# A change to a kernel

A Trainium2 kernel in Tile for eight cores. Each change is traced through the code before it is run; then its result is given, and at the end why.

## The inputs

From the reference program:

~~~python
kernel_name = 'mk_cond_seq_d2_seqx_r4_610567'
~~~

The reference program's inputs, by name, type and shape, before any split over the cores:

~~~text
x: bfloat16 [8, 256, 288]
cond_1152: bfloat16 [8, 288]
L0_cond_qkv_w: bfloat16 [288, 864]
L0_cond_qkv_b: bfloat16 [864]
L0_cond_proj_w: bfloat16 [288, 288]
L0_cond_proj_b: bfloat16 [288]
L0_cond_fc1_w: bfloat16 [288, 1152]
L0_cond_fc1_b: bfloat16 [1152]
L0_cond_fc2_w: bfloat16 [1152, 288]
L0_cond_fc2_b: bfloat16 [288]
L0_cond_ada_w: bfloat16 [288, 1728]
L0_cond_ada_b: bfloat16 [1728]
L1_cond_g1: bfloat16 [1]
L1_cond_g2: bfloat16 [1]
L1_cond_qkv_w: bfloat16 [864, 288]
L1_cond_qkv_b: bfloat16 [864]
L1_cond_qg: bfloat16 [1]
L1_cond_kg: bfloat16 [1]
L1_cond_proj_w: bfloat16 [288, 288]
L1_cond_proj_b: bfloat16 [288]
L1_cond_fc1_w: bfloat16 [1152, 288]
L1_cond_fc1_b: bfloat16 [1152]
L1_cond_fc2_w: bfloat16 [288, 1152]
L1_cond_fc2_b: bfloat16 [288]
L1_cond_ada_w: bfloat16 [1728, 288]
L1_cond_ada_b: bfloat16 [1728]
~~~

## The kernel

This version passes the check below. Lines that stand in the diff are not repeated here, as marked.

~~~python
import math
import concourse.tile as tile
import concourse.bass as bass
from concourse import mybir
from concourse.masks import make_identity
dt = mybir.dt
A = mybir.ActivationFunctionType
O = mybir.AluOpType
X = mybir.AxisListType.X
BF = dt.bfloat16
F32 = dt.float32
# ... lines 12 to 135 stand in the diff
                rs = tmp.tile([128, 1], F32, name="rs")
                if layer == 0:
                    V.bn_stats(st[:], xr[:, t, :])
                    V.bn_aggr(mv[:], st[:])
                    S.activation(rs[:], mv[:, 1:2], A.Ln, bias=epst[:])
                    S.activation(rs[:], rs[:], A.Exp, scale=-0.5)
                    V.tensor_scalar(xn[:, t, :], xr[:, t, :], mv[:, 0:1], rs[:], O.subtract, O.mult)
                else:
# ... lines 144 to 202 stand in the diff
            for i in range(8):
                T.transpose(pt[:, i].rearrange("p j d -> p (j d)"), grp(2, slice(0, 128), i), ident[:])
            V.tensor_copy(ve[:, :, :, 0:DH], pt[:, :, :, 0:DH])
            for ih in range(2):
                for q in range(2):
                    for jl in range(2):
                        for i in range(4):
# ... lines 210 to 268 stand in the diff
                sp = pb.tile([128, 2, 2, 256], F32, name="pb")
                for kt in range(2):
                    for j in range(2):
# ... lines 272 to 278 stand in the diff
                    for t in range(2):
                        for kt in range(2):
# ... lines 281 to 378 stand in the diff
~~~

## The check

Each version is built for the chip and then run in the instruction-level simulator with its race detector on. The run must end, and the outputs must be finite and agree with the reference within bounds. A version can fail by a data race, a semaphore race, a deadlock, NaN or inf, wrong values, a read of memory that it has not written, or a refusal by the build. The simulator fills memory that was never written with NaN and refuses most reads of bytes that still belong to an earlier tile. Tile gives a tile its slot at its first write; tiles of one tag take their slots in the order in which the code first writes them, while other ready work may be reordered; a deadlock over slots is found when the kernel is built.

## Change 1, to the kernel above

~~~diff
--- before.py
+++ after.py
@@ -12,124 +12,144 @@
 D = 288
 H = 16
 DH = 18
+GROUPS = [list(range(8))]
 def input_shard_spec():
     b = ("core_a", "core_b", "hbm")
-    return {"x": (b, None, None), "cond_1152": (b, None)}
+    return {
+        "x": (b, None, None),
+        "L1_cond_qkv_w": (b, None),
+        "L1_cond_proj_w": (b, None),
+        "L1_cond_ada_w": (b, None),
+        "L1_cond_ada_b": (b,),
+    }
+def view(base, *dims):
+    return bass.AP(tensor=base.tensor, offset=base.offset, ap=[list(base.ap[0])] + [list(d) for d in dims])
 def kernel(tc, ins, outs):
     nc = tc.nc
     V, S, T, G = nc.vector, nc.scalar, nc.tensor, nc.gpsimd
+    KC = (96, 96, 97)
     with tc.sbuf_pool(name="cst", bufs=1) as cst, \
          tc.sbuf_pool(name="wts", bufs=1) as wts, \
          tc.sbuf_pool(name="act", bufs=1) as act, \
          tc.sbuf_pool(name="tmp", bufs=3) as tmp, \
+         tc.tile_pool(name="drm", bufs=1, space=bass.MemoryType.DRAM) as drm, \
          tc.psum_pool(name="pb", bufs=2) as pb, \
          tc.psum_pool(name="pm", bufs=2) as pm, \
          tc.psum_pool(name="pv", bufs=2) as pv:
         xbf = act.tile([128, 2, D], BF, name="xbf")
-        nc.sync.dma_start(out=xbf[:], in_=ins["x"][0].rearrange("(t p) d -> p t d", p=128))
-        cT = cst.tile([96, 3], BF, name="cT")
-        nc.sync.dma_start(out=cT[:], in_=ins["cond_1152"][0].rearrange("(c p) -> p c", p=96))
-        def kxn(name, src, bias, n, eng=nc.sync, split=None, pad=0):
-            w = wts.tile([97, 3, n + pad], BF, name=name)
-            if pad:
-                G.memset(w[:, :, n:n + pad], 0.0)
-            v = src.rearrange("(c p) d -> p c d", p=96)
-            for lo, hi in (split or [(0, n)]):
-                eng.dma_start(out=w[0:96, :, lo:hi], in_=v[:, :, lo:hi])
-            eng.dma_start(out=w[96:97, 2, 0:n], in_=bias[:].unsqueeze(0))
-            return w
-        ada0 = kxn("ada0", ins["L0_cond_ada_w"], ins["L0_cond_ada_b"], 6 * D, nc.sync, [(0, 2 * D), (2 * D, 6 * D)])
-        wqkv0 = kxn("wqkv0", ins["L0_cond_qkv_w"], ins["L0_cond_qkv_b"], 3 * D, nc.scalar, pad=16)
+        xv = ins["x"][0].rearrange("(m b f u) d -> b m f (u d)", m=8, b=2, f=8)
+        for b in range(2):
+            nc.sync.dma_start(out=xbf[64 * b:64 * b + 64].rearrange("p u d -> p (u d)"), in_=xv[b])
+        call = cst.tile([8, D], BF, name="call")
+        nc.sync.dma_start(out=call[:], in_=ins["cond_1152"][:, :])
+        dpid = V.partition_id()
+        def rows96(t, src, lo=0, hi=None, eng=nc.sync):
+            eng.dma_start(out=t[0:96, :, lo:hi], in_=src.rearrange("(c p) d -> p c d", p=96)[:, :, lo:hi])
+        def row(dst, src, eng=nc.sync):
+            eng.dma_start(out=dst, in_=src[:].unsqueeze(0))
+        wqkv0 = wts.tile([97, 3, 3 * D + 16], BF, name="wqkv0")
+        G.memset(wqkv0[:, :, 3 * D:], 0.0)
+        rows96(wqkv0, ins["L0_cond_qkv_w"], 0, 3 * D, nc.scalar)
+        ada0 = wts.tile([97, 3, 6 * D], BF, name="ada0")
+        rows96(ada0, ins["L0_cond_ada_w"], 0, 2 * D)
+        row(wqkv0[96:97, 2, 0:3 * D], ins["L0_cond_qkv_b"], nc.scalar)
+        row(ada0[96:97, 2, :], ins["L0_cond_ada_b"])
+        sq_ = wts.tile([108, D], BF, name="sq_")
+        nc.sync.dma_start(out=sq_[:], in_=ins["L1_cond_qkv_w"][:, :])
+        sp_ = wts.tile([36, D], BF, name="sp_")
+        nc.sync.dma_start(out=sp_[:], in_=ins["L1_cond_proj_w"][:, :])
+        sa_ = wts.tile([108, 2, D], BF, name="sa_")
+        nc.sync.dma_start(out=sa_[:], in_=ins["L1_cond_ada_w"].rearrange("(c p) d -> p c d", p=108))
+        pid = nc.sync.partition_id()
+        s1_ = wts.tile([128, 2, D], BF, name="s1_")
+        nc.sync.dma_start(out=s1_[:, 0, :], in_=ins["L1_cond_fc1_w"][bass.ds(pid * 128, 128), :])
+        nc.sync.dma_start(out=s1_[:, 1, :], in_=ins["L1_cond_fc1_w"][1024:1152, :])
+        s2_ = wts.tile([96, 3, 2, 128], BF, name="s2_")
+        f2v = ins["L1_cond_fc2_w"].rearrange("(c p) d -> p c d", p=96)
+        nc.sync.dma_start(out=s2_[:, :, 0, :], in_=f2v[:, :, bass.ds(pid * 128, 128)])
+        nc.sync.dma_start(out=s2_[:, :, 1, :], in_=f2v[:, :, 1024:1152])
+        aT1 = wts.tile([97, 3, 216], BF, name="aT1")
+        row(aT1[96:97, 2, :], ins["L1_cond_ada_b"])
         wp0 = wts.tile([72, 4, D], BF, name="wp0")
-        nc.sync.dma_start(out=wp0[:], in_=ins["L0_cond_proj_w"].rearrange("(c p) d -> p c d", p=72))
+        wpv = ins["L0_cond_proj_w"].rearrange("(g f u d) n -> u g f d n", g=2, f=4, u=2)
+        for c in range(4):
+            nc.sync.dma_start(out=wp0[:, c, :], in_=wpv[c // 2, c % 2])
         bp0 = wts.tile([1, D], BF, name="bp0")
-        nc.sync.dma_start(out=bp0[:], in_=ins["L0_cond_proj_b"][:].unsqueeze(0))
-        w10 = kxn("w10", ins["L0_cond_fc1_w"], ins["L0_cond_fc1_b"], 4 * D)
+        row(bp0[:], ins["L0_cond_proj_b"])
+        rows96(ada0, ins["L0_cond_ada_w"], 2 * D, 6 * D)
+        w10 = wts.tile([97, 3, 4 * D], BF, name="w10")
+        rows96(w10, ins["L0_cond_fc1_w"], 0, 4 * D)
+        row(w10[96:97, 2, :], ins["L0_cond_fc1_b"])
         w20 = wts.tile([128, 9, D], BF, name="w20")
         nc.sync.dma_start(out=w20[:], in_=ins["L0_cond_fc2_w"].rearrange("(c p) d -> p c d", p=128))
         b20 = wts.tile([1, D], BF, name="b20")
-        nc.sync.dma_start(out=b20[:], in_=ins["L0_cond_fc2_b"][:].unsqueeze(0))
-        def rows(name, src, n):
-            k = n // 128 if n % 128 == 0 else None
-            p = 128 if k else 96
-            w = wts.tile([p, n // p, src.shape[1]], BF, name=name)
-            nc.sync.dma_start(out=w[:], in_=src.rearrange("(c p) d -> p c d", p=p))
-            return w
-        rada1 = rows("rada1", ins["L1_cond_ada_w"], 6 * D)
-        rqkv1 = rows("rqkv1", ins["L1_cond_qkv_w"], 3 * D)
-        rp1 = rows("rp1", ins["L1_cond_proj_w"], D)
-        r11 = rows("r11", ins["L1_cond_fc1_w"], 4 * D)
-        r21 = rows("r21", ins["L1_cond_fc2_w"], D)
-        def kxn_t(name, bias, n, pad=0):
-            w = wts.tile([97, 3, n + pad], BF, name=name)
-            if pad:
-                G.memset(w[:, :, n:n + pad], 0.0)
-            nc.sync.dma_start(out=w[96:97, 2, 0:n], in_=bias[:].unsqueeze(0))
-            return w
-        ada1 = kxn_t("ada1", ins["L1_cond_ada_b"], 6 * D)
-        wqkv1 = kxn_t("wqkv1", ins["L1_cond_qkv_b"], 3 * D, 16)
-        wp1 = kxn_t("wp1", ins["L1_cond_proj_b"], D)
-        w11 = kxn_t("w11", ins["L1_cond_fc1_b"], 4 * D)
-        w21 = wts.tile([128, 9, D], BF, name="w21")
+        row(b20[:], ins["L0_cond_fc2_b"])
+        NR = 272
+        wA = wts.tile([97, 8, 3, NR], BF, name="wA")
+        for lo, n, nm in ((0, 108, "qkv"), (108, 128, "fc1"), (236, 36, "proj")):
+            nc.sync.dma_start(out=wA[96:97, :, 2, lo:lo + n],
+                              in_=ins["L1_cond_%s_b" % nm][0:8 * n].rearrange("(o r n) -> o r n", o=1, r=8))
+        w18 = wts.tile([97, 3, 128], BF, name="w18")
+        row(w18[96:97, 2, :], ins["L1_cond_fc1_b"][1024:1152])
+        w2A = wts.tile([128, 8, D], BF, name="w2A")
+        w28 = wts.tile([128, D], BF, name="w28")
         b21 = wts.tile([1, D], BF, name="b21")
-        nc.sync.dma_start(out=b21[:], in_=ins["L1_cond_fc2_b"][:].unsqueeze(0))
+        row(b21[:], ins["L1_cond_fc2_b"])
         gv = cst.tile([128, 4], BF, name="gv")
         for i, n in enumerate(("g1", "g2", "qg", "kg")):
             nc.sync.dma_start(out=gv[:, i:i + 1], in_=ins["L1_cond_" + n][:].unsqueeze(0).to_broadcast([128, 1]))
         S.preload_act_table_set("natural_log_exp_and_others")
         ident = cst.tile([128, 128], BF, name="ident")
         make_identity(nc, ident[:])
-        mask = cst.tile([128, 128], BF, name="mask")
-        i8 = cst.tile([128, 8], F32, name="i8")
-        V.tensor_reduce(i8[:], ident[:].rearrange("p (k m) -> p m k", m=8), X, O.add)
-        V.tensor_copy(mask[:].rearrange("p (h m) -> p h m", m=8), i8[:].unsqueeze(1).to_broadcast([128, H, 8]))
         epst = cst.tile([128, 1], F32, name="epst")
         V.memset(epst[:], 1e-6)
-        ones = cst.tile([1, 128], BF, name="ones")
+        ln256 = cst.tile([128, 1], F32, name="ln256")
+        V.memset(ln256[:], 0.5 * math.log(65536.0))
+        ones = cst.tile([96, 128], BF, name="ones")
         V.memset(ones[:], 1.0)
-        sel = cst.tile([128, 8, 32], BF, name="sel")
+        sel = cst.tile([128, 4, 16], BF, name="sel")
         V.memset(sel[:], 0.0)
-        selT = cst.tile([32, 8, 128], BF, name="selT")
         for j in range(4):
-            b = sel[32 * j:32 * j + DH, 0, j:j + 1]
-            V.memset(bass.AP(tensor=b.tensor, offset=b.offset, ap=[list(b.ap[0]), [36, 8]]), 1.0)
-        for i in range(8):
-            pt = pm.tile([32, 128], BF, name="pm")
-            T.transpose(pt[:], sel[:, i, :], ident[:])
-            V.tensor_copy(selT[:, i, :], pt[:])
-        e = cst.tile([96, 3], F32, name="e")
-        S.activation(e[:], cT[:], A.Exp, scale=-1.0)
+            V.memset(view(sel[32 * j:32 * j + DH, 0, j:j + 1], [20, 4]), 1.0)
+        selT = cst.tile([16, 4, 128], BF, name="selT")
+        oh = cst.tile([128, H, 8], BF, name="oh")
+        nb = cst.tile([128, 128], BF, name="nb")
+        for j in range(4):
+            r = slice(32 * j, 32 * j + 32)
+            G.tensor_copy(oh[r], ident[r, 32 * j:32 * j + 8].unsqueeze(1).to_broadcast([32, H, 8]))
+        G.tensor_scalar(nb[:], oh[:].rearrange("p a m -> p (a m)"), -1.0, 1e30, O.add, O.mult)
+        perm = cst.tile([128, 4, 128], BF, name="perm")
+        for j in range(4):
+            for r in range(4):
+                s = j ^ r
+                G.tensor_copy(view(perm[:, j, 64 * (s & 1) + 8 * (s >> 1):][:, 0:1], [16, 4], [1, 8]),
+                              view(ident[:, 8 * r:8 * r + 1], [32, 4], [1, 8]))
+        pt = pm.tile([96, 3, 8], BF, name="pm")
+        for c in range(3):
+            T.transpose(pt[:, c, :], call[:, 96 * c:96 * c + 96], ident[0:8, 0:8])
+        e = cst.tile([96, 3, 8], F32, name="e")
+        S.activation(e[:], pt[:], A.Exp, scale=-1.0)
         V.tensor_scalar(e[:], e[:], 1.0, None, O.add)
         V.reciprocal(e[:], e[:])
+        scA = cst.tile([97, 3, 8], BF, name="scA")
+        V.memset(scA[96:97], 1.0)
+        V.tensor_tensor(scA[0:96], pt[:], e[:], O.mult)
         sc = cst.tile([97, 3], BF, name="sc")
-        V.memset(sc[96:97, :], 1.0)
-        V.tensor_tensor(sc[0:96, :], cT[:], e[:], O.mult)
+        V.tensor_copy(sc[:].unsqueeze(2), scA[:, :, bass.ds(dpid, 1)])
         def ada_cols(w, mts, out):
             p = pm.tile([96, 18], F32, name="pm")
             for mt in mts:
                 for c in range(3):
-                    k = 97 if c == 2 else 96
-                    T.matmul(p[:, mt:mt + 1], lhsT=w[0:k, c, mt * 96:(mt + 1) * 96], rhs=sc[0:k, c:c + 1],
+                    T.matmul(p[:, mt:mt + 1], lhsT=w[0:KC[c], c, mt * 96:(mt + 1) * 96], rhs=sc[0:KC[c], c:c + 1],
                              start=(c == 0), stop=(c == 2))
             V.tensor_copy(out[:, mts[0]:mts[-1] + 1], p[:, mts[0]:mts[-1] + 1])
-        def gate_bc(w, mt, out, tanh):
-            p = pm.tile([128, D], F32, name="pm")
-            for c in range(3):
-                k = 97 if c == 2 else 96
-                T.matmul(p[:], lhsT=sc[0:k, c:c + 1].to_broadcast([k, 128]), rhs=w[0:k, c, mt * 96:mt * 96 + D],
-                         start=(c == 0), stop=(c == 2))
-            if tanh:
-                t = tmp.tile([128, D], F32, name="gt")
-                S.activation(t[:], p[:], A.Exp, scale=2.0)
-                V.tensor_scalar(t[:], t[:], 1.0, None, O.add)
-                V.reciprocal(t[:], t[:])
-                V.tensor_scalar(out[:], t[:], -2.0, 1.0, O.mult, O.add)
-            else:
-                V.tensor_copy(out[:], p[:])
         xr = act.tile([128, 2, D], F32, name="xr")
         V.tensor_copy(xr[:], xbf[:])
         def normed_T(layer, onep, shift):
             xn = tmp.tile([128, 2, D], BF, name="xn")
+            hT = tmp.tile([97, 3, 256], BF, name="hT")
+            V.memset(hT[96:97, 2, :], 1.0)
+            pt = pm.tile([96, 3, 256], BF, name="pm")
             for t in range(2):
                 st = tmp.tile([128, 6], F32, name="st")
                 mv = tmp.tile([128, 2], F32, name="mv")
@@ -144,59 +164,59 @@
                     sq = tmp.tile([128, D], F32, name="sq")
                     S.activation(sq[:], xr[:, t, :], A.Square, accum_out=rs[:])
                     V.tensor_scalar(rs[:], rs[:], 1e-24, None, O.max)
-                    S.activation(rs[:], rs[:], A.Ln)
-                    S.activation(rs[:], rs[:], A.Exp, scale=-0.5)
+                    S.activation(rs[:], rs[:], A.Ln, scale=65536.0)
+                    S.activation(rs[:], rs[:], A.Exp, scale=-0.5, bias=ln256[:])
                     V.tensor_scalar(xn[:, t, :], xr[:, t, :], rs[:], None, O.mult)
-            hT = tmp.tile([97, 3, 256], BF, name="hT")
-            V.memset(hT[96:97, 2, :], 1.0)
-            pt = pm.tile([96, 3, 256], BF, name="pm")
-            for t in range(2):
                 for c in range(3):
                     T.transpose(pt[:, c, t * 128:(t + 1) * 128], xn[:, t, c * 96:(c + 1) * 96], ident[:])
             for c in range(3):
-                V.tensor_scalar(hT[0:96, c, :], pt[:, c, :], onep[:, c:c + 1], shift[:, c:c + 1], O.mult, O.add)
+                if c == 1:
+                    S.activation(hT[0:96, c, :], pt[:, c, :], A.Identity, scale=onep[:, c:c + 1], bias=shift[:, c:c + 1])
+                else:
+                    V.tensor_scalar(hT[0:96, c, :], pt[:, c, :], onep[:, c:c + 1], shift[:, c:c + 1], O.mult, O.add)
             return hT
-        def proj_heads(p, hT, wqkv, col0, a):
-            for c in range(3):
-                k = 97 if c == 2 else 96
-                for j in range(4):
-                    o = col0 + (4 * a + j) * DH
-                    T.matmul(p[32 * j:32 * j + 32, :], lhsT=wqkv[0:k, c, o:o + 32], rhs=hT[0:k, c, :],
-                             start=(c == 0), stop=(c == 2))
-        def attn0(hT, wqkv, wp, g1):
-            qkv = act.tile([128, 3, H, 64], BF, name="qkv0")
+        def attn0(hT, wp, bp):
+            qkv = act.tile([128, 3, 4, 4, 64], BF, name="qkv0")
             n = 0
             for s in (1, 0, 2):
-                p = pb.tile([128, 4, 256], F32, name="pb")
+                p = pb.tile([128, 4, 4, 64], F32, name="pb")
                 for a in range(4):
-                    proj_heads(p[:, a, :], hT, wqkv, s * D, a)
-                dst = qkv[:, s].rearrange("p (a jj) t -> p a jj t", jj=4)
-                for j in range(4):
-                    for jj in range(4):
-                        o, i = dst[32 * j:32 * j + 32, :, jj, :], p[32 * jj:32 * jj + 32, :, 64 * j:64 * j + 64]
+                    for c in range(3):
+                        for jj in range(4):
+                            o = s * D + (4 * a + jj) * DH
+                            rhs = view(hT[0:KC[c], c, 64 * jj:64 * jj + 1], [-128 if jj & 2 else 128, 2],
+                                       [-64 if jj & 1 else 64, 2], [1, 64])
+                            T.matmul(p[32 * jj:32 * jj + 32, a], lhsT=wqkv0[0:KC[c], c, o:o + 32], rhs=rhs,
+                                     start=(c == 0), stop=(c == 2))
+                for r in range(4):
+                    w = {0: 128, 2: 64}.get(r, 32)
+                    for q in range(0, 128, w):
+                        q2 = 32 * ((q // 32) ^ r)
+                        o, i = qkv[q:q + w, s, :, r, :], p[q2:q2 + w, :, r, :]
                         if n % 2:
                             S.copy(o, i)
                         else:
                             V.tensor_copy(o, i)
                         n += 1
-            def grp(s, rows, i):
-                b = qkv[rows, s, 0, i:i + 1]
-                return bass.AP(tensor=b.tensor, offset=b.offset, ap=[list(b.ap[0]), [8, 128]])
+            def grp(s, rows, f):
+                return view(qkv[rows, s, 0, 0, f:f + 1], [8, 128])
             o = [pv.tile([128, 16, DH + 1], F32, name="pv") for _ in range(2)]
             pes = {}
             for ih in range(2):
                 sp = [pb.tile([128, 2, 4, 128], F32, name="pb") for _ in range(2)]
+                for j in range(4):
+                    r = slice(32 * j, 32 * j + 8)
+                    T.matmul(sp[j // 2][:, j % 2], lhsT=oh[r].rearrange("p a m -> p (a m)"),
+                             rhs=nb[r].unsqueeze(1).to_broadcast([8, 4, 128]), start=True, stop=False)
                 for i in range(4):
                     for j in range(4):
                         r = slice(32 * j, 32 * j + DH)
                         T.matmul(sp[j // 2][:, j % 2, i, :], lhsT=grp(1, r, 4 * ih + i), rhs=grp(0, r, 4 * ih + i),
-                                 start=True, stop=True)
+                                 start=False, stop=(i == 3))
                 for q in range(2):
-                    pe = tmp.tile([128, 8, 128], BF, name="pe")
+                    pe = tmp.tile([128, 8, 128], BF, name="pe", bufs=4)
                     S.activation(pe[:], sp[q][:].rearrange("p a i c -> p (a i) c"), A.Exp, scale=DH ** -0.5)
-                    pn = tmp.tile([128, 8, 128], BF, name="pn", bufs=4)
-                    V.scalar_tensor_tensor(pn[:], pe[:], 3e38, mask[:].unsqueeze(1).to_broadcast([128, 8, 128]), O.min, O.mult)
-                    pes[ih, q] = pn
+                    pes[ih, q] = pe
             ve = act.tile([128, 8, 4, DH + 1], BF, name="ve")
             V.memset(ve[:, :, :, DH:DH + 1], 1.0)
             pt = pm.tile([128, 8, 4, 32], BF, name="pm")
@@ -210,59 +230,62 @@
                             T.matmul(o[q][:, jl * 8 + ih * 4 + i, :], lhsT=pes[ih, q][:, jl * 4 + i, :],
                                      rhs=ve[:, 4 * ih + i, 2 * q + jl, :], start=True, stop=True)
             at = tmp.tile([128, 2, 2, 8, DH], BF, name="at")
-            for q in range(2):
-                rc = tmp.tile([128, H, 1], F32, name="rc")
-                V.reciprocal(rc[:], o[q][:, :, DH:DH + 1])
-                V.tensor_tensor(at[:, q].rearrange("p a i d -> p (a i) d"), o[q][:, :, 0:DH], rc[:].to_broadcast([128, H, DH]), O.mult)
-            aT = tmp.tile([72, 2, 2, H, 4, 4], BF, name="aT0")
-            pt = pm.tile([72, 2, 4, 128], BF, name="pm")
-            for j in range(4):
-                for hf in range(2):
-                    T.transpose(pt[:, hf, j, :], at[:, j // 2, j % 2, 4 * hf:4 * hf + 4, :].rearrange("p i d -> p (i d)"), ident[:])
-            for hf in range(2):
-                for ml in range(2):
-                    src = pt[:, hf].rearrange("p j (h mh ml) -> p h j mh ml", mh=4, ml=2)[:, :, :, :, ml]
-                    V.tensor_copy(aT[:, hf, ml], src)
+            for u in range(2):
+                rc = tmp.tile([128, 2, 8, 1], F32, name="rc")
+                ou = o[u][:].rearrange("p (b f) d -> p b f d", b=2)
+                V.reciprocal(rc[:], ou[:, :, :, DH:DH + 1])
+                V.tensor_tensor(at[:, :, u], ou[:, :, :, 0:DH], rc[:].to_broadcast([128, 2, 8, DH]), O.mult)
+            aT = tmp.tile([72, 4, 256], BF, name="aT0")
+            pt = pm.tile([72, 4, 256], BF, name="pm")
+            for b in range(2):
+                for c in range(4):
+                    T.transpose(pt[:, c, 128 * b:128 * b + 128],
+                                at[:, b, c // 2, 4 * (c % 2):4 * (c % 2) + 4, :].rearrange("p f d -> p (f d)"),
+                                perm[:, 2 * (c // 2) + b, :])
+                (V.tensor_copy if b else S.copy)(aT[:, :, 128 * b:128 * b + 128], pt[:, :, 128 * b:128 * b + 128])
             for t in range(2):
                 p = pv.tile([128, D], F32, name="pv")
                 for c in range(4):
-                    T.matmul(p[:], lhsT=aT[:, c % 2, c // 2, 8 * t:8 * t + 8].rearrange("p h j m -> p (h j m)"), rhs=wp[:, c, :],
-                             start=(c == 0), stop=False)
-                T.matmul(p[:], lhsT=ones[:], rhs=bp0[:], start=False, stop=True)
-                u = tmp.tile([128, D], F32, name="u")
-                V.tensor_tensor(u[:], p[:], g1[:], O.mult)
-                V.tensor_tensor(xr[:, t, :], xr[:, t, :], u[:], O.add)
-        def attn1(hT, wqkv, wp, g1):
+                    T.matmul(p[:], lhsT=aT[:, c, t * 128:(t + 1) * 128], rhs=wp[:, c, :], start=(c == 0), stop=False)
+                T.matmul(p[:], lhsT=ones[0:1, :], rhs=bp[:], start=False, stop=True)
+                V.tensor_tensor(xr[:, t, :], xr[:, t, :], p[:], O.add)
+        def attn1(hT, wp):
             qk = act.tile([128, 4, 2, 256], BF, name="qk")
-            for g in range(4):
-                p = pm.tile([128, 2, 256], F32, name="pm")
-                for s in range(2):
-                    proj_heads(p[:, s, :], hT, wqkv, s * D, g)
-                V.tensor_copy(qk[:, g], p[:])
+            sq = act.tile([128, 4, 2, 256], BF, name="sqk")
             v = act.tile([128, 2, H, DH + 1], BF, name="v1")
             V.memset(v[:, :, :, DH:DH + 1], 1.0)
+            for hf in range(2):
+                for g in (2 * hf, 2 * hf + 1):
+                    p = pm.tile([128, 2, 256], F32, name="pm")
+                    for s in range(2):
+                        for c in range(3):
+                            for j in range(4):
+                                o = s * D + (4 * g + j) * DH
+                                T.matmul(p[32 * j:32 * j + 32, s, :], lhsT=wA[0:KC[c], o // 108, c, o % 108:o % 108 + 32],
+                                         rhs=hT[0:KC[c], c, :], start=(c == 0), stop=(c == 2))
+                    S.copy(qk[:, g], p[:])
+                    V.tensor_tensor(sq[:, g], qk[:, g], qk[:, g], O.mult)
+                p = pm.tile([16, 256], F32, name="pm")
+                for i in range(4):
+                    T.matmul(p[:], lhsT=sel[:, i, :], rhs=sq[:, 2 * hf + i // 2, i % 2, :], start=(i == 0), stop=(i == 3))
+                rn = tmp.tile([16, 256], F32, name="rn")
+                rnb = tmp.tile([16, 256], BF, name="rnb")
+                V.tensor_scalar(rn[:], p[:], 1e-24, None, O.max)
+                S.activation(rn[:], rn[:], A.Ln, scale=65536.0)
+                S.activation(rnb[:], rn[:], A.Exp, scale=-0.5, bias=ln256[0:16, :])
+                for g in (2 * hf, 2 * hf + 1):
+                    p = pm.tile([128, 2, 256], F32, name="pm")
+                    for s in range(2):
+                        T.matmul(p[:, s, :], lhsT=selT[:, 2 * (g % 2) + s, :], rhs=rnb[:], start=True, stop=True)
+                    V.tensor_tensor(qk[:, g], qk[:, g], p[:], O.mult)
             for t in range(2):
                 p = pv.tile([128, D], F32, name="pv")
-                for c in range(3):
-                    k = 97 if c == 2 else 96
-                    T.matmul(p[:], lhsT=hT[0:k, c, t * 128:(t + 1) * 128], rhs=wqkv[0:k, c, 2 * D:3 * D],
-                             start=(c == 0), stop=(c == 2))
-                S.copy(v[:, t, :, 0:DH], p[:].rearrange("p (h d) -> p h d", h=H))
-            sq = act.tile([128, 4, 2, 256], BF, name="sqk")
-            V.tensor_tensor(sq[:], qk[:], qk[:], O.mult)
-            p = pm.tile([32, 256], F32, name="pm")
-            for i in range(8):
-                T.matmul(p[:], lhsT=sel[:, i, :], rhs=sq[:, i // 2, i % 2, :], start=(i == 0), stop=(i == 7))
-            rn = act.tile([32, 256], F32, name="rn")
-            rnb = act.tile([32, 256], BF, name="rnb")
-            V.tensor_scalar(rn[:], p[:], 1e-24, None, O.max)
-            S.activation(rn[:], rn[:], A.Ln, scale=65536.0)
-            S.activation(rnb[:], rn[:], A.Exp, scale=-0.5, bias=ln256[0:32, :])
-            for g in range(4):
-                p = pm.tile([128, 2, 256], F32, name="pm")
-                for s in range(2):
-                    T.matmul(p[:, s, :], lhsT=selT[:, 2 * g + s, :], rhs=rnb[:], start=True, stop=True)
-                V.tensor_tensor(qk[:, g], qk[:, g], p[:], O.mult)
+                for o in (576, 648, 756):
+                    n = 108 - o % 108
+                    for c in range(3):
+                        T.matmul(p[:, o - 576:o - 576 + n], lhsT=hT[0:KC[c], c, t * 128:(t + 1) * 128],
+                                 rhs=wA[0:KC[c], o // 108, c, o % 108:108], start=(c == 0), stop=(c == 2))
+                V.tensor_copy(v[:, t, :, 0:DH], p[:].rearrange("p (h d) -> p h d", h=H))
             o = [pv.tile([128, H, DH + 1], F32, name="pv") for _ in range(2)]
             for hp in range(8):
                 g, j0 = hp // 2, 2 * (hp % 2)
@@ -272,7 +295,7 @@
                         r = slice(32 * (j0 + j), 32 * (j0 + j) + DH)
                         T.matmul(sp[:, j, kt, :], lhsT=qk[r, g, 1, kt * 128:(kt + 1) * 128], rhs=qk[r, g, 0, :],
                                  start=True, stop=True)
-                pe = tmp.tile([128, 2, 2, 256], BF, name="pe")
+                pe = tmp.tile([128, 2, 2, 256], BF, name="pe1")
                 S.activation(pe[:], sp[:], A.Exp, scale=gs[:, 2:3])
                 for j in range(2):
                     h = 2 * hp + j
@@ -281,98 +304,155 @@
                             T.matmul(o[t][:, h, :], lhsT=pe[:, j, kt, t * 128:(t + 1) * 128], rhs=v[:, kt, h, :],
                                      start=(kt == 0), stop=(kt == 1))
             at = tmp.tile([128, 2, H, DH], BF, name="at")
+            aT = tmp.tile([97, 3, 256], BF, name="aT")
+            V.memset(aT[96:97, 2, :], 1.0)
+            pt = pm.tile([96, 3, 256], BF, name="pm")
             for t in range(2):
                 rc = tmp.tile([128, H, 1], F32, name="rc")
                 V.reciprocal(rc[:], o[t][:, :, DH:DH + 1])
                 V.tensor_tensor(at[:, t], o[t][:, :, 0:DH], rc[:].to_broadcast([128, H, DH]), O.mult)
-            aT = tmp.tile([97, 3, 256], BF, name="aT")
-            V.memset(aT[96:97, 2, :], 1.0)
-            pt = pm.tile([96, 3, 256], BF, name="pm")
-            for t in range(2):
                 for c in range(3):
                     T.transpose(pt[:, c, t * 128:(t + 1) * 128],
                                 at[:, t].rearrange("p h d -> p (h d)")[:, c * 96:(c + 1) * 96], ident[:])
-            V.tensor_copy(aT[0:96], pt[:])
+                (V.tensor_copy if t else S.copy)(aT[0:96, :, 128 * t:128 * t + 128], pt[:, :, 128 * t:128 * t + 128])
             for t in range(2):
                 p = pv.tile([128, D], F32, name="pv")
                 for c in range(3):
-                    k = 97 if c == 2 else 96
-                    T.matmul(p[:], lhsT=aT[0:k, c, t * 128:(t + 1) * 128], rhs=wp[0:k, c, :],
+                    T.matmul(p[:], lhsT=aT[0:KC[c], c, t * 128:(t + 1) * 128], rhs=wp[0:KC[c], :, c, :],
                              start=(c == 0), stop=(c == 2))
-                u = tmp.tile([128, D], F32, name="u")
-                V.tensor_tensor(u[:], p[:], g1[:], O.mult)
-                V.tensor_tensor(xr[:, t, :], xr[:, t, :], u[:], O.add)
-        def layer(L, ada, wqkv, wp, w1, w2, b2):
-            acol = act.tile([96, 18], F32, name="acol%d" % L)
-            ada_cols(ada, range(0, 6), acol)
-            onep = act.tile([96, 6], F32, name="onep%d" % L)
-            V.tensor_scalar(onep[:, 0:3], acol[:, 3:6], 1.0, None, O.add)
-            if L:
-                V.tensor_scalar(onep[:, 0:3], onep[:, 0:3], gs[0:96, 0:1], None, O.mult)
-            hT = normed_T(L, onep[:, 0:3], acol[:, 0:3])
-            ada_cols(ada, range(9, 15), acol)
-            V.tensor_scalar(onep[:, 3:6], acol[:, 12:15], 1.0, None, O.add)
-            if L:
-                V.tensor_scalar(onep[:, 3:6], onep[:, 3:6], gs[0:96, 1:2], None, O.mult)
-            g1 = act.tile([128, D], F32, name="g1_%d" % L)
-            gate_bc(ada, 6, g1, L == 1)
-            g2 = act.tile([128, D], F32, name="g2_%d" % L)
-            gate_bc(ada, 15, g2, L == 1)
-            (attn1 if L else attn0)(hT, wqkv, wp, g1)
-            hT = normed_T(L, onep[:, 3:6], acol[:, 9:12])
-            m = act.tile([128, 9, 256], BF, name="m%d" % L)
+                V.tensor_tensor(xr[:, t, :], xr[:, t, :], p[:], O.add)
+        def mlp(hT, w1, w2, b2, func, out):
+            m = act.tile([128, 9, 256], BF, name="m")
+            po = [pv.tile([128, D], F32, name="pv") for _ in range(2)]
             for q in range(3):
                 n = 4 if q < 2 else 1
                 p = pb.tile([128, 4, 256], F32, name="pb")
                 for i in range(n):
-                    mt = 4 * q + i
                     for c in range(3):
-                        k = 97 if c == 2 else 96
-                        T.matmul(p[:, i, :], lhsT=w1[0:k, c, mt * 128:(mt + 1) * 128], rhs=hT[0:k, c, :],
-                                 start=(c == 0), stop=(c == 2))
-                S.activation(m[:, 4 * q:4 * q + n, :], p[:, 0:n, :], A.Gelu_apprx_tanh if L else A.Gelu)
-            if L == 0:
-                S.preload_act_table_set("natural_log_exp_and_others")
-            for t in range(2):
-                p = pv.tile([128, D], F32, name="pv")
+                        T.matmul(p[:, i, :], lhsT=w1(4 * q + i, c), rhs=hT[0:KC[c], c, :], start=(c == 0), stop=(c == 2))
+                S.activation(m[:, 4 * q:4 * q + n, :], p[:, 0:n, :], func)
+            for t in range(2):
                 for c in range(9):
-                    T.matmul(p[:], lhsT=m[:, c, t * 128:(t + 1) * 128], rhs=w2[:, c, :], start=(c == 0), stop=False)
-                T.matmul(p[:], lhsT=ones[:], rhs=b2[:], start=False, stop=True)
-                u = tmp.tile([128, D], F32, name="u")
-                V.tensor_tensor(u[:], p[:], g2[:], O.mult)
-                if L == 0:
-                    V.tensor_tensor(xr[:, t, :], xr[:, t, :], u[:], O.add)
-                else:
-                    V.tensor_tensor(xo[:, t, :], xr[:, t, :], u[:], O.add)
+                    T.matmul(po[t][:], lhsT=m[:, c, t * 128:(t + 1) * 128], rhs=w2(c), start=(c == 0), stop=False)
+                T.matmul(po[t][:], lhsT=ones[0:1, :], rhs=b2[:], start=False, stop=True)
+                V.tensor_tensor(out[:, t, :], xr[:, t, :], po[t][:], O.add)
+        acol0 = act.tile([96, 18], F32, name="acol0")
+        onep0 = act.tile([96, 6], F32, name="onep0")
+        ada_cols(ada0, range(0, 6), acol0)
+        V.tensor_scalar(onep0[:, 0:3], acol0[:, 3:6], 1.0, None, O.add)
+        hT = normed_T(0, onep0[:, 0:3], acol0[:, 0:3])
+        g0 = [act.tile([128, D], BF, name="g0_%d" % i) for i in range(2)]
+        wp0g = wts.tile([72, 4, D], BF, name="wp0g")
+        bp0g = wts.tile([1, D], BF, name="bp0g")
+        w20g = wts.tile([128, 9, D], BF, name="w20g")
+        b20g = wts.tile([1, D], BF, name="b20g")
+        def fold0():
+            ada_cols(ada0, range(9, 15), acol0)
+            V.tensor_scalar(onep0[:, 3:6], acol0[:, 12:15], 1.0, None, O.add)
+            for i, mt in enumerate((6, 15)):
+                p = pm.tile([128, D], F32, name="pm")
+                for c in range(3):
+                    T.matmul(p[:], lhsT=sc[0:KC[c], c:c + 1].to_broadcast([KC[c], 128]),
+                             rhs=ada0[0:KC[c], c, mt * 96:mt * 96 + D], start=(c == 0), stop=(c == 2))
+                V.tensor_copy(g0[i][:], p[:])
+            G.tensor_tensor(wp0g[:], wp0[:], g0[0][0:72].unsqueeze(1).to_broadcast([72, 4, D]), O.mult)
+            G.tensor_tensor(bp0g[:], bp0[:], g0[0][0:1], O.mult)
+            G.tensor_tensor(w20g[:], w20[:], g0[1][:].unsqueeze(1).to_broadcast([128, 9, D]), O.mult)
+            G.tensor_tensor(b20g[:], b20[:], g0[1][0:1], O.mult)
+        myA = wts.tile([96, 3, NR], BF, name="myA")
+        my2 = wts.tile([128, D], BF, name="my2")
+        a1d = drm.tile([8, 216], F32, name="a1d")
+        acol1 = act.tile([96, 18], F32, name="acol1")
+        onep1 = act.tile([96, 6], F32, name="onep1")
         gs = cst.tile([128, 3], F32, name="gs")
-        V.tensor_scalar(gs[:, 0:2], gv[:, 0:2], math.sqrt(D), None, O.mult)
-        V.tensor_tensor(gs[:, 2:3], gv[:, 2:3], gv[:, 3:4], O.mult)
-        V.tensor_scalar(gs[:, 2:3], gs[:, 2:3], math.sqrt(DH), None, O.mult)
-        ln256 = cst.tile([128, 1], F32, name="ln256")
-        V.memset(ln256[:], 0.5 * math.log(65536.0))
-        def t_rows(dst, src, n):
-            p0 = src.shape[0]
-            for i in range(n // p0):
-                pt = pm.tile([96, 3, 128], BF, name="pm")
-                for c in range(3):
-                    T.transpose(pt[:, c, 0:p0], src[:, i, c * 96:(c + 1) * 96], ident[0:p0, 0:p0])
-                V.tensor_copy(dst[0:96, :, i * p0:(i + 1) * p0], pt[:, :, 0:p0])
+        def share1():
+            G.tensor_scalar(gs[:, 0:2], gv[:, 0:2], math.sqrt(D), None, O.mult)
+            G.tensor_tensor(gs[:, 2:3], gv[:, 2:3], gv[:, 3:4], O.mult)
+            G.tensor_scalar(gs[:, 2:3], gs[:, 2:3], math.sqrt(DH), None, O.mult)
+            for i in range(4):
+                pt = pm.tile([16, 128], BF, name="pm")
+                T.transpose(pt[:], sel[:, i, :], ident[:])
+                S.copy(selT[:, i, :], pt[:])
+            for c in range(3):
+                pt = pm.tile([96, 2, 108], BF, name="pm")
+                for i in range(2):
+                    T.transpose(pt[:, i, :], sa_[:, i, 96 * c:96 * c + 96], ident[0:108, 0:108])
+                S.copy(aT1[0:96, c, :], pt[:].rearrange("p i n -> p (i n)"))
+            p = pm.tile([8, 216], F32, name="pm")
+            for c in range(3):
+                T.matmul(p[:], lhsT=scA[0:KC[c], c, :], rhs=aT1[0:KC[c], c, :], start=(c == 0), stop=(c == 2))
+            a1 = act.tile([8, 216], F32, name="a1")
+            S.copy(a1[:], p[:])
+            for c in range(3):
+                pt = pm.tile([96, NR], BF, name="pm")
+                cs = slice(96 * c, 96 * c + 96)
+                T.transpose(pt[:, 0:108], sq_[:, cs], ident[0:108, 0:108])
+                T.transpose(pt[:, 108:236], s1_[:, 0, cs], ident[:])
+                T.transpose(pt[:, 236:272], sp_[:, cs], ident[0:36, 0:36])
+                S.copy(myA[:, c, :], pt[:])
+            pt = pm.tile([128, 2, D], BF, name="pm")
+            for i in range(2):
+                for c in range(3):
+                    T.transpose(pt[:, i, 96 * c:96 * c + 96], s2_[:, c, i, :], ident[0:96, 0:96])
+            S.copy(my2[:], pt[:, 0, :])
+            S.copy(w28[:], pt[:, 1, :])
+            pt = pm.tile([96, 3, 128], BF, name="pm")
+            for c in range(3):
+                T.transpose(pt[:, c, :], s1_[:, 1, 96 * c:96 * c + 96], ident[:])
+            S.copy(w18[0:96], pt[:])
+            with tc.collective(replica_groups=GROUPS, shared_outs=[wA[0:96], w2A[:], a1d[:]], sems=1) as cc:
+                (recv,) = cc.sems
+                n = cc.remote_dma_broadcast_einops(a1d[:], a1[:], remote_sem=recv, rearrange="R S f -> S R f")
+                n += cc.remote_dma_broadcast_einops(wA[0:96].rearrange("p r c n -> p r (c n)"), myA[:].rearrange("p c n -> p (c n)"),
+                                                    remote_sem=recv, repeat="R p f -> S p R f")
+                n += cc.remote_dma_broadcast_einops(w2A[:], my2[:], remote_sem=recv, repeat="R p f -> S p R f")
+                cc.wait_inc(recv, n, acquire=[wA[0:96], w2A[:], a1d[:]])
+        wp1g = wts.tile([97, 8, 3, 36], BF, name="wp1g")
+        w21g = wts.tile([128, 9, D], BF, name="w21g")
+        b21g = wts.tile([1, D], BF, name="b21g")
+        g1t = [act.tile([128, D], BF, name="g1_%d" % i) for i in range(2)]
+        def fold1():
+            nc.sync.dma_start(out=acol1[:], in_=a1d[:].rearrange("r f -> (r f)").rearrange("(v p) -> p v", p=96))
+            for i in range(2):
+                V.tensor_scalar(onep1[:, 3 * i:3 * i + 3], acol1[:, 9 * i + 3:9 * i + 6], 1.0, None, O.add)
+                V.tensor_scalar(onep1[:, 3 * i:3 * i + 3], onep1[:, 3 * i:3 * i + 3], gs[0:96, i:i + 1], None, O.mult)
+            th = act.tile([96, 2, 3], F32, name="th")
+            S.activation(th[:], acol1[:].rearrange("p (i v) -> p i v", i=2)[:, :, 6:9], A.Exp, scale=2.0)
+            V.tensor_scalar(th[:], th[:], 1.0, None, O.add)
+            V.reciprocal(th[:], th[:])
+            V.tensor_scalar(th[:], th[:], -2.0, 1.0, O.mult, O.add)
+            for i in range(2):
+                dg = tmp.tile([96, 3, 96], BF, name="dg")
+                for c in range(3):
+                    V.tensor_scalar(dg[:, c, :], ident[0:96, 0:96], th[:, i, c:c + 1], None, O.mult)
+                p = pm.tile([128, D], F32, name="pm")
+                T.matmul(p[:], lhsT=ones[:], rhs=dg[:].rearrange("p c n -> p (c n)"), start=True, stop=True)
+                V.tensor_copy(g1t[i][:], p[:])
+            gr = g1t[0][:].rearrange("p (r n) -> p r n", r=8)
+            G.tensor_tensor(wp1g[0:96], wA[0:96, :, :, 236:272], gr[0:96].unsqueeze(2).to_broadcast([96, 8, 3, 36]), O.mult)
+            G.tensor_tensor(wp1g[96:97, :, 2], wA[96:97, :, 2, 236:272], gr[96:97], O.mult)
+            G.tensor_tensor(w21g[:, 0:8], w2A[:], g1t[1][:].unsqueeze(1).to_broadcast([128, 8, D]), O.mult)
+            G.tensor_tensor(w21g[:, 8], w28[:], g1t[1][:], O.mult)
+            G.tensor_tensor(b21g[:], b21[:], g1t[1][0:1], O.mult)
+        fold0()
+        attn0(hT, wp0g, bp0g)
+        share1()
+        hT = normed_T(0, onep0[:, 3:6], acol0[:, 9:12])
+        mlp(hT, lambda i, c: w10[0:KC[c], c, 128 * i:128 * i + 128], lambda c: w20g[:, c, :], b20g, A.Gelu, xr)
+        S.preload_act_table_set("natural_log_exp_and_others")
+        fold1()
+        hT = normed_T(1, onep1[:, 0:3], acol1[:, 0:3])
+        attn1(hT, wp1g)
+        hT = normed_T(1, onep1[:, 3:6], acol1[:, 9:12])
         xo = act.tile([128, 2, D], BF, name="xo")
-        layer(0, ada0, wqkv0, wp0, w10, w20, b20)
-        t_rows(ada1, rada1, 6 * D)
-        t_rows(wqkv1, rqkv1, 3 * D)
-        t_rows(wp1, rp1, D)
-        t_rows(w11, r11, 4 * D)
-        for c in range(9):
-            pt = pm.tile([128, 3, 96], BF, name="pm")
-            for i in range(3):
-                T.transpose(pt[:, i, :], r21[:, i, c * 128:(c + 1) * 128], ident[0:96, 0:96])
-            V.tensor_copy(w21[:, c, :], pt[:].rearrange("p a b -> p (a b)"))
-        layer(1, ada1, wqkv1, wp1, w11, w21, b21)
+        mlp(hT, lambda i, c: (wA[0:KC[c], i, c, 108:236] if i < 8 else w18[0:KC[c], c, :]),
+            lambda c: w21g[:, c, :], b21g, A.Gelu_apprx_tanh, xo)
         every = act.tile([128, 8, 2 * D], BF, name="every")
-        with tc.collective(replica_groups=[list(range(8))], shared_outs=[every[:]], sems=1) as cc:
+        with tc.collective(replica_groups=GROUPS, shared_outs=[every[:]], sems=1) as cc:
             (recv,) = cc.sems
             cc.remote_dma_broadcast_einops(every[:], xo[:].rearrange("p t d -> p (t d)"), remote_sem=recv, repeat="R p f -> S p R f")
             cc.wait_inc(recv, 16, acquire=[every[:]])
-        nc.sync.dma_start(out=outs[0].rearrange("r (t p) d -> p r t d", p=128),
-                          in_=every[:].rearrange("p r (t d) -> p r t d", t=2))
+        ov = outs[0].rearrange("r (m b f u) d -> b m f r (u d)", m=8, b=2, f=8)
+        for b in range(2):
+            for m in range(8):
+                nc.sync.dma_start(out=ov[b, m], in_=every[64 * b + 8 * m:64 * b + 8 * m + 8])
~~~

### Trace

1. Hunks in order.
 - Setup: new shard specs for four L1 tensors, helper `view`, `KC`, DRAM pool `drm`. `x` is loaded in the order (m b f u), all conds go to `call`, and the L1 fc1 and fc2 weights are split by `pid`. Among the new tiles are `wA`, `w18`, `w2A`, `w28`.
 - Constants: `oh`, `nb`, `perm`, smaller `sel`/`selT`, and `sc` picked by `dpid`.
 - `normed_T`: transposes move into the loop, and one chunk goes to the Scalar engine.
 - `attn0`: permuted token columns, mask added by matmul, tag `pe` with four buffers, and a `perm` transpose.
 - `attn1`: weights from `wA`, norms in two halves, tag `pe1`.
 - `mlp`, `fold0`, `share1` (a collective of three broadcasts), `fold1`, and the output DMAs.

2. Token order. `xbf[64b + 8m + f, u]` holds row 32m+16b+2f+u. Transposed column t*128+p therefore has t=u, and a 64-column block is 2u+b with 8m+f inside it. The output `ov[b, m]` has shape [f, r, (u d)] and takes partitions 64b+8m..+8 of `every`, the same map reversed. Closed.

3. Does the projection place tokens and heads correctly? For jj=3 the view starts at 192 with steps -128, -64, 1, giving blocks 192, 128, 64, 0. Slot r is block jj^r. For jj=0 it is 0, 64, 128, 192. The copies move quadrant q^r to q for slot r: w=128 at r=0; w=64 at r=2 (0→64, 64→0); w=32 at r=1 and 3. Partition block j then holds tokens of block j, with head 4a+(j^r) in slot (a,r). Highest weight column: 576+270+32=878, below 880, and the pad is zeroed by `G.memset`. Closed.

4. Shapes there: out is [32,4,64] and rhs is [K,2,2,64], 256 columns each. Likewise `wp[0:KC[c], :, c, :]` is [K,8,36] against 288 columns, and the x load is [64,576] against [8,8,576]. The element order agrees in each. Whether the builder requires equal dimension lists is not shown; no refusal follows from the printed lines.

5. Mask by matmul. `oh[32j+k, a, m]` is 1 at k=m, and `nb` is 0 there and -1e30 elsewhere. Over eight rows the product is 0 for equal m and -1e30 otherwise. Do the later matmuls accumulate? `sp[j // 2][:, j % 2]` is 4*128 fp32 = 2048 bytes, one whole bank per j. The mask matmul has `start=True` over all 512 columns, and the four score matmuls have `start=False` on disjoint 128-column slices. By the Trainium skill's PSUM page, set bits add, and no other `first_mm` hits that bank meanwhile. Each bank is written only from row tile 32j, so two row tiles never share one. Exp of about -2e29 gives 0; the diagonal m=m term keeps each denominator positive. No inf times zero remains. Closed.

6. Output permutation of attn0. The reference layout is row 16h + n//16, feature (n%16)*18+d. With n=32m+16b+2f+u, the row is 16h+2m+b and the feature is (2f+u)*18+d. The row in x order is u'=b, b'=h&1, m'=h>>1, f'=m, so column 128b+64(h&1)+8(h>>1)+m. `perm` for j=2u+b puts slot (a,r,m) at 64(s&1)+8(s>>1)+16a+m with s=j^r, and h=4a+s gives exactly that. `wp0[:, c]` takes u=c//2, g=c%2, matching `at[:, b, c // 2, 4 * (c % 2)...]`. A non-identity operand in `T.transpose`: the skill's TensorE page gives out = in.T @ identity, so a permutation acts as one. Transposes write even runs into `pt` (2048 bytes, one bank). Closed on that formula.

7. Pools and slots. PSUM: `pb` 2 banks × 2, `pm` 1 × 2, `pv` 1 × 2, eight in all. `pes` keeps four `pe` tiles and the tag has four buffers. In attn0, `o` holds both `pv` slots until `at` is written, and only then is `p` written; no earlier release depends on it. `mlp` writes two `po`, and `out` releases them. `normed_T` has no other `pm` writer between its first and last transpose. SBUF: weights are about 74 KB per partition, and with the rest the total stays under 208 KiB. No cycle.

8. Layer 1 weights. Shards: qkv 108 rows, proj 36, ada 216, fc1 slice 128. `myA` packs 108+128+36=272=NR at bf16 offsets 0, 216, 472 bytes, all 4-byte aligned. Head column o=s*288+18h lies in rank o//108 and stays whole since 108=6*18. At offset 90 the 32-wide read reaches 122, into fc1 columns, which are written; those 14 junk rows are zeroed by `selT` and left out by `DH`. V pieces: 576 gives n=72, 648 gives 108, 756 gives 108, total 288; the groups run one after another in the bank. Closed.

9. Row 96: is any of it read unwritten? Reads with 97 rows occur only at c=2. `wA[96:97, :, 2]` is filled for 0:108, 108:236, 236:272; `w18`, `aT1`, `w10`, `ada0`, `wqkv0` each get their row. `wp1g[96:97, :, 2]` is written by `G.tensor_tensor`. `scA[96:97]` is set for all c, so the dynamic copy into `sc` reads written bytes. Closed.

10. Norm helper: `sel` step 20 over slabs of 16 puts slab i at column 4i+j. In each half i=2(g%2)+s, and `selT` uses the same index. Ln with 65536 plus `ln256` gives the inverse square root. Closed.

11. `share1`. `a1` is [8 conds, 216], and "R S f -> S R f" gives each core its own cond from all ranks. `a1d` flattens to 1728=18*96 into `acol1`. All broadcasts use `recv`, and `cc.wait_inc(recv, n, ...)` acquires all three destinations. Can a partial completion satisfy it? The wait is for the sum of the three, so only all increments meet it, provided the calls return their counts; that return is not shown. The three destinations have single-use tags, so no earlier tile owns the bytes, and `fold1` reads after the acquire. The final collective has its own `sems=1`. No race found.

12. `fold0`/`fold1`. Gates multiply output columns, so scaling `wp`, `w2` and biases by column equals scaling p. `ones[96,128]` with diagonal `dg` broadcasts tanh to [128,288]. GpSimd operands `g0`, `g1t`, `w28`, `wA` are all SBUF. Closed.

13. Dynamic slices: `pid` is read on `nc.sync` and used by sync DMAs; `dpid` is read on the Vector engine and used there. Maximum offset is 7*128+128=1024, inside 1152. Engines match.

14. No wrong index, unwritten read or slot cycle was found. The riskiest new access is the remote write into `wA[0:96]`, `w2A`, `a1d`, closed by `cc.wait_inc(recv, n, acquire=[wA[0:96], w2A[:], a1d[:]])`. What stays open is builder strictness on the unequal shapes of step 4. The forecast is a pass.

Verdict before the run: it passes the check (chance of passing: 70 in 100).

### Result

The version passed the check.

## Why change 1 passed

A near version read memory that it had not written, or went out of bounds:

~~~text
concourse.bass_interp.WorkerFailure: Worker process crashed during simulation: 1 (exit code 1), 2 (exit code 1), 3 (exit code 1), 4 (exit code 1), 6 (exit code 1), 7 (exit code 1), 8 (exit code 1)
Worker 1 raised RuntimeError: Attempt to read data for sbuf tensor wA_162 (id: 21) accessed memory that's partially uninitialized
(The other workers' errors are in this exception's `raised`, and on stderr.)
~~~

From that version to this one:

~~~diff
--- before.py
+++ after.py
@@ -429,6 +429,7 @@
                 T.matmul(p[:], lhsT=ones[:], rhs=dg[:].rearrange("p c n -> p (c n)"), start=True, stop=True)
                 V.tensor_copy(g1t[i][:], p[:])
-            G.tensor_tensor(wp1g[:], wA[:, :, :, 236:272],
-                            g1t[0][0:97].rearrange("p (r n) -> p r n", r=8).unsqueeze(2).to_broadcast([97, 8, 3, 36]), O.mult)
+            gr = g1t[0][:].rearrange("p (r n) -> p r n", r=8)
+            G.tensor_tensor(wp1g[0:96], wA[0:96, :, :, 236:272], gr[0:96].unsqueeze(2).to_broadcast([96, 8, 3, 36]), O.mult)
+            G.tensor_tensor(wp1g[96:97, :, 2], wA[96:97, :, 2, 236:272], gr[96:97], O.mult)
             G.tensor_tensor(w21g[:, 0:8], w2A[:], g1t[1][:].unsqueeze(1).to_broadcast([128, 8, D]), O.mult)
             G.tensor_tensor(w21g[:, 8], w28[:], g1t[1][:], O.mult)
~~~

Row 96 of `wA` is the easiest place to break. The collective fills `wA[0:96]` only. Row 96 is filled by the bias DMAs, into `out=wA[96:97, :, 2, lo:lo + n]`, so row 96 at c=0 and c=1 is never written by anyone.

The near version read `wA[:, :, :, 236:272]`, all 97 rows and all three c. That takes in row 96 at c=0 and 1, and its run stopped with a read of `wA_162` that is "partially uninitialized". Only the `wp1g` product differs between the two versions, and with it changed the check passes, so the message names that read.

This version splits it: `wA[0:96, :, :, 236:272]` reads what the broadcast delivered, and `wA[96:97, :, 2, 236:272]` reads only the proj bias, which the DMA with lo=236, n=36 wrote. The matmuls agree with the split: `wp[0:KC[c], :, c, :]` takes 97 rows only at c=2, since `KC = (96, 96, 97)`, so the unwritten part of `wp1g` is not read either.

The deciding rule, that a read of never-written bytes can fail a version, comes from the message and the check.

The pushed rows are held by `acquire=[wA[0:96], w2A[:], a1d[:]]`: later reads of those buffers on this core wait for the announced count.

On a chip. No chip run of this version is shown, and a pass in the simulator leaves that open.

The trace in hindsight. The forecast was right. Step 9 decided it: it names row 96, the c=2 limit and the `wp1g[96:97, :, 2]` write. It does not quote the companion `wA[0:96, :, :, 236:272]`.

Step 9 is false in "Reads with 97 rows occur only at c=2": `scA[:, :, bass.ds(dpid, 1)]` reads 97 rows at all three c; it is safe because `V.memset(scA[96:97], 1.0)` fills them, as the same step later says.



The result settles the shape doubt of step 4 and the unshown counts of step 11.

To carry over. When a tile is filled by two writers over different rows and sub-blocks, as a broadcast into rows 0 to 95 and a bias DMA into row 96 at one chunk only, check that every bulk elementwise read stays inside the union of what they wrote.
